# A change to a kernel

A Trainium2 kernel in raw Bass. Each change is traced through the code before it is run; then its result is given, and at the end why.

## The inputs

The reference program's inputs, by name, type and shape:

~~~text
x: float32 [8, 256, 256]
ctx_1024: float32 [8, 256, 256]
L0_attn_Wqkv: float32 [256, 768]
L0_attn_bqkv: float32 [768]
L0_attn_Wout: float32 [256, 256]
L0_attn_bout: float32 [256]
L0_xattn_Wq: float32 [256, 256]
L0_xattn_bq: float32 [256]
L0_xattn_Wk: float32 [256, 256]
L0_xattn_bk: float32 [256]
L0_xattn_Wv: float32 [256, 256]
L0_xattn_bv: float32 [256]
L0_xattn_Wo: float32 [256, 256]
L0_xattn_bo: float32 [256]
L0_ffn_W1: float32 [1024, 256]
L0_ffn_b1: float32 [1024]
L0_ffn_W2: float32 [256, 1024]
L0_ffn_b2: float32 [256]
L1_attn_W_write: float32 [256, 256]
L1_attn_W_read: float32 [256, 256]
L1_attn_decay: float32 [4]
L1_attn_log_alpha: float32 [4]
L1_xattn_W_qa: float32 [8, 256, 256]
L1_xattn_b_qa: float32 [8, 256]
L1_xattn_W_ka: float32 [8, 256, 256]
L1_xattn_b_ka: float32 [8, 256]
L1_xattn_W_va: float32 [8, 256, 256]
L1_xattn_b_va: float32 [8, 256]
L1_xattn_W_qt: float32 [8, 256, 256]
L1_xattn_b_qt: float32 [8, 256]
L1_xattn_W_kt: float32 [8, 256, 256]
L1_xattn_b_kt: float32 [8, 256]
L1_xattn_W_vt: float32 [8, 256, 256]
L1_xattn_b_vt: float32 [8, 256]
L1_xattn_W_o: float32 [8, 256, 256]
L1_xattn_b_o: float32 [8, 256]
L1_xattn_W_ffn: float32 [8, 256, 256]
L1_xattn_b_ffn: float32 [8, 256]
L1_xattn_gamma: float32 [8, 256]
L1_xattn_beta: float32 [8, 256]
L1_xattn_gating_factor: float32 [8]
L1_ffn_Wg: float32 [256, 8]
L1_ffn_bg: float32 [8]
L1_ffn_W1: float32 [8, 256, 1024]
L1_ffn_W2: float32 [8, 1024, 256]
L1_ffn_W3: float32 [8, 256, 1024]
~~~

## The kernel

This version passes the check below. Parts that the changes do not touch are left out, as marked.

~~~python
import numpy as np
import concourse.bass as bass
from concourse import mybir
from concourse.alu_op_type import AluOpType as ALU
from collections import namedtuple
from contextlib import ExitStack
F32 = mybir.dt.float32
BF16 = mybir.dt.bfloat16
I32 = mybir.dt.int32
U32 = mybir.dt.uint32
ACT = mybir.ActivationFunctionType
AX = mybir.AxisListType
# ... lines 13 to 15 left out
D = 256
NT = T // P
# ... lines 18 to 47 left out
TOPK = 2
SLOTS = 256
SHIFTS = (7, 8)
TILES = 24
TABLE = TILES
PIECES_OF_TILE = 6
ST = SLOTS // P
PAIR_TILES, SINGLE_TILES = 15, 9
SIZES = [1 if i % 2 == 0 and i // 2 < SINGLE_TILES - 1 or i == TILES - 1 else ST for i in range(TILES)]
assert TILES == PAIR_TILES + SINGLE_TILES and SIZES.count(1) == SINGLE_TILES and PAIR_TILES * ST + SINGLE_TILES >= TOK * TOPK // P + E - 1
COLUMN = [PAIR_TILES + SIZES[:i].count(1) if SIZES[i] == 1 else SIZES[:i].count(ST) for i in range(TILES)]
# ... lines 59 to 144 left out
    0x3 1x2 0x2 1x2 0x4 1x14 0x2 1x6 0x1 1x2 0x4 1x1 0x6 1x1 0x1 1x7 0x1 1x1 0x5 1x1 0x5 1x1 0x2 1x4 0x1 1x2 0x2 1x6 0x1
    1x1 0x4 1x4 0x2 1x3 0x1 1x1 0x1 1x2 0x2 1x1 0x2 1x1 0x1 1x1 0x12 1x3 0x1 1x1 0x1 1x12 0x10 1x1 0x3 1x10 0x1 1x1 0x1
    1x3 4x1 1x1 4x1 0x1 4x1 0x2 1x1 0x3 4x2 1x1 4x1 0x1 1x1 0x1 1x1 0x1 1x1 0x8 1x1 0x6 1x1 0x21 1x1 0x3 1x1 0x9 1x1 0x5
    1x8 0x3 1x18 0x7 1x2 0x20 1x1 0x2 1x9 0x7 1x12 0x3 1x32 0x1 1x7 0x1 1x2 0x2 1x3 0x2 1x1 0x2 1x1 0x2 1x2 0x1 1x2 0x3
    1x2 0x2 1x2 0x2 1x1 0x11 1x3 0x3 1x2 0x2 1x2 0x4 1x14 0x2 1x6 0x1 1x2 0x1 1x1 0x7 1x1 0x2 1x2 0x1 1x6 0x1 1x1 0x5 1x1
    0x7 1x4 0x1 1x2 0x2 1x6 0x1 1x1 0x4 1x4 0x2 1x3 0x1 1x1 0x1 1x2 0x2 1x1 0x2 1x1 0x1 1x1 0x12 1x3 0x1 1x1 0x1 1x12 0x10
    1x1 0x3 1x10 0x1 1x1 0x1 1x3 4x1 1x1 4x1 0x1 4x1 0x2 1x1 0x3 4x2 1x1 4x1 0x1 1x1 0x1 1x1 0x1 1x1 0x8 1x1 0x5 1x1 0x22
    1x1 0x3 1x1 0x9 1x1 0x5 1x8 0x2 1x18 0x28 1x2 0x2 1x10 0x7 1x12 0x3 1x32 0x1 1x7 0x1 1x2 0x2 1x3 0x2 1x1 0x2 1x1 0x2
    1x2 0x1 1x2 0x3 1x2 0x2 1x2 0x2 1x1 0x11 1x3 0x3 1x2 0x2 1x2 0x4 1x14 0x2 1x6 0x1 1x2 0x4 1x1 0x6 1x1 0x1 1x7 0x1 1x1
    0x5 1x1 0x5 1x1 0x2 1x4 0x1 1x2 0x2 1x6 0x1 1x1 0x4 1x4 0x2 1x3 0x1 1x1 0x1 1x2 0x2 1x1 0x2 1x1 0x1 1x1 0x12 1x3 0x1
    1x1 0x1 1x12 0x10 1x1 0x3 1x10 0x1 1x1 0x1 1x3 4x1 1x1 4x1 1x1 4x4 2x1 3x1""",
    "dve": """0x7 1x3 0x2 1x2 0x3 3x2 0x4 1x1 0x5 1x1 0x8 3x1 0x2 3x1 1x17 3x1 1x1 3x1 1x1 3x1 1x5 0x1 3x3 0x2 3x1 0x5 3x1 0x1 3x5
    1x1 0x4 1x2 3x1 1x5 3x1 1x4 3x1 0x1 1x2 0x5 1x4 3x1 0x5 1x1 0x41 1x8 0x2 1x2 0x1 1x8 0x1 1x2 0x1 1x26 0x1 1x3 0x1 1x1
    0x3 1x1 0x7 1x1 0x5 1x1 0x5 1x20 0x6 1x3 0x2 1x1 0x2 1x1 0x1 1x1 0x1 1x3 0x1 1x1 0x1 1x1 0x2 1x1 0x1 1x1 0x1 1x1 0x1
    1x3 0x2 1x2 0x2 1x2 0x4 1x1 0x2 1x1 0x5 1x2 0x6 1x2 0x5 1x2 0x2 1x2 0x1 1x3 0x2 1x4 0x5 1x1 0x5 1x21 0x1 1x1 0x4 1x1
    0x3 1x2 0x1 1x1 4x3 0x1 4x1 0x3 4x2 1x1 0x5 1x1 0x4 1x1 0x5 1x1 0x8 4x2 0x2 4x2 1x1 4x1 1x2 4x1 1x10 0x1 1x5 0x6 1x2
    0x1 1x1 0x1 1x1 0x3 1x1 0x7 1x5 0x19 1x1 0x1 1x16 0x22 1x1 0x4 1x9 0x2 1x2 0x1 1x8 0x1 1x2 0x1 1x26 0x1 1x3 0x1 1x1
    0x3 1x1 0x7 1x1 0x10 1x21 0x6 1x3 0x2 1x1 0x2 1x1 0x1 1x1 0x1 1x3 0x1 1x1 0x1 1x1 0x2 1x1 0x1 1x1 0x1 1x1 0x1 1x3 0x1
    1x2 0x2 1x1 0x4 1x1 0x2 1x1 0x5 1x2 0x6 1x2 0x5 1x2 0x2 1x2 0x1 1x3 0x2 1x4 0x5 1x1 0x5 1x21 0x1 1x1 0x4 1x1 0x3 1x2
    0x1 1x1 4x3 0x1 4x2 0x3 4x2 1x1 0x5 1x1 0x4 1x1 0x5 1x1 0x8 4x3 0x2 4x2 1x1 4x1 1x2 4x1 1x10 0x1 1x5 0x7 1x2 0x1 1x1
    0x2 1x1 0x7 1x1 0x1 1x5 0x19 1x1 0x1 1x16 0x5 1x1 0x21 1x9 0x2 1x2 0x1 1x8 0x1 1x2 0x1 1x26 0x1 1x3 0x1 1x1 0x3 1x1
    0x7 1x1 0x10 1x21 0x6 1x3 0x2 1x1 0x2 1x1 0x1 1x1 0x1 1x4 0x1 1x1 0x1 1x1 0x2 1x1 0x2 1x2 0x1 1x2 0x1 1x2 0x2 1x1 0x4
    1x1 0x2 1x1 0x5 1x2 0x6 1x2 0x5 1x2 0x2 1x2 0x1 1x3 0x2 1x4 0x5 1x1 0x5 1x21 0x1 1x1 0x4 1x1 0x3 1x2 0x1 1x1 4x3 0x1
    4x2 0x3 4x2 1x1 0x5 1x1 0x4 1x1 0x5 1x1 0x8 4x3 0x2 4x2 1x1 4x1 1x2 4x1 1x10 0x1 1x5 0x6 1x2 0x1 1x1 0x1 1x1 0x3 1x1
    0x7 1x5 0x19 1x1 0x1 1x16 0x22 1x1 0x4 1x9 0x2 1x2 0x1 1x8 0x1 1x2 0x1 1x26 0x1 1x3 0x1 1x1 0x3 1x1 0x7 1x1 0x10 1x21
    0x6 1x3 0x2 1x1 0x2 1x1 0x1 1x1 0x1 1x3 0x1 1x1 0x1 1x1 0x2 1x1 0x1 1x1 0x1 1x1 0x1 1x3 0x1 1x2 0x2 1x1 0x4 1x1 0x2
    1x1 0x5 1x2 0x6 1x2 0x5 1x2 0x2 1x2 0x1 1x3 0x2 1x4 0x5 1x1 0x5 1x21 0x1 1x1 0x4 1x1 0x3 1x2 0x1 1x1 4x3 1x1 4x2 1x1
    4x1 1x1 4x1 1x1 4x7 2x1""",
    "act": """0x6 3x2 0x1 1x4 0x5 3x1 1x3 0x6 1x5 0x8 1x5 0x2 1x1 0x1 1x7 0x2 1x1 0x1 1x6 0x3 1x2 0x12 1x13 0x4 1x4 0x14 1x1 0x2 1x5
    0x1 1x11 0x2 1x2 0x10 1x8 0x1 1x2 0x2 1x2 0x4 1x1 0x8 1x1 0x1 1x12 0x11 1x6 0x5 1x5 0x5 1x10 0x1 4x2 1x1 4x3 0x10 4x4
    0x1 1x2 0x5 1x3 0x8 1x5 0x9 1x4 0x2 1x2 0x1 1x8 0x2 1x6 0x7 1x15 0x4 1x4 0x14 1x1 0x2 1x5 0x1 1x11 0x2 1x2 0x10 1x8
    0x1 1x2 0x2 1x2 0x3 1x1 0x8 1x1 0x1 1x11 0x11 1x6 0x5 1x5 0x5 1x10 0x1 4x1 1x1 4x4 0x10 4x4 0x1 4x1 1x2 0x5 1x3 0x8
    1x5 0x9 1x4 0x2 1x2 0x1 1x8 0x3 1x6 0x6 1x15 0x4 1x4 0x14 1x1 0x2 1x5 0x1 1x11 0x2 1x2 0x9 1x1 0x1 1x9 0x3 1x2 0x3 1x1
    0x8 1x1 0x1 1x11 0x11 1x6 0x5 1x5 0x5 1x10 0x1 4x1 1x1 4x4 0x10 4x5 0x1 1x2 0x5 1x3 0x8 1x5 0x9 1x4 0x2 1x2 0x1 1x8
    0x2 1x6 0x7 1x15 0x4 1x4 0x14 1x1 0x2 1x5 0x1 1x11 0x2 1x2 0x10 1x8 0x1 1x2 0x2 1x2 0x3 1x1 0x8 1x1 0x1 1x11 0x11 1x6
    0x5 1x5 0x5 1x10 0x1 4x1 1x1 4x9 2x1""",
    "pool": """1x2 0x4 1x2 4x3 0x3 1x3 0x2 1x2 0x2 1x2 0x5 1x1 0x1 1x5 0x3 1x1 4x4 1x2 0x2 4x1 1x2 4x2 0x3 1x3 0x2 1x2 0x2 1x2 0x5
    1x1 0x1 1x5 0x3 1x1 4x3 1x2 0x2 4x1 1x2 4x2 0x3 1x3 0x2 1x2 0x2 1x2 0x5 1x1 0x1 1x5 0x3 1x1 4x3 1x2 0x2 4x1 1x2 4x2
    0x3 1x3 0x2 1x2 0x2 1x2 0x5 1x1 0x1 1x5 0x2 1x2 4x4 2x1 3x1""",
    "sp": """3x16 0x3 1x3 0x2 1x2 0x2 1x2 0x2 1x2 0x2 1x2 0x2 1x2 0x1 1x1 2x1""",
}
NORMS = 6
PER_BATCH = {"input_turned": 16, "input": 16, "context": 16, "stored": 16, "res": 5, "variance": NORMS, "rstd": NORMS, "normed": NORMS,
             "n_landmarks": 1, "n_half": 4, "n_neg": 1, "n_shift": 2 * PINV_ITERS, "n_zeros": 1, "n_exp2": 1, "n_a": 1, "n_answers": 1,
             "n_ones": 1,
# ... lines 190 to 196 stand in the diff
def words(kind, shape):
    n = int(np.prod(shape))
    n = n if kind == F32 else (n + 1) // 2
    return n + n % 2
def words_before(table, name):
    names = list(table)
    return words_of({n: table[n] for n in names[:names.index(name)]})
def words_of(table):
    return sum(words(kind, shape) for kind, *shape in table.values())
def carve(arena, sizes):
    at, out = 0, {}
    for name, (kind, *shape) in sizes.items():
        n = int(np.prod(shape))
        w = words(kind, shape)
        v = arena[:, at:at + w]
        if kind == BF16:
            v = v.bitcast(BF16)
        v = v[:, 0:n]
        if len(shape) == 2:
            v = v.rearrange("p (a b) -> p a b", a=shape[0])
        if len(shape) == 3:
            v = v.rearrange("p (a b c) -> p a b c", a=shape[0], b=shape[1])
        if len(shape) == 4:
            v = v.rearrange("p (a b c d) -> p a b c d", a=shape[0], b=shape[1], c=shape[2])
        out[name] = v
        at += w
    return out, at
NYSTROM = {
    "q": (F32, NC, T), "k": (F32, NC, T), "qb": (BF16, NC, T), "kb": (BF16, NC, T),
    "v": (F32, NT, H0, VW), "qs": (F32, NC, M), "ks": (F32, NC, M), "kl": (F32, NC, M),
    "qlm": (F32, NC, 2, M), "klm": (F32, NC, 2, M), "qlmb": (BF16, NC, 2, M), "klmb": (BF16, NC, 2, M),
    "mx1": (F32, GROUPS32, NT * 4), "mx3": (F32, GROUPS32, NC), "mx2": (F32, PAIRS), "sum2": (F32, PAIRS), "rs2": (F32, PAIRS),
    "neg": (BF16, 3, P), "negT": (BF16, 3, P), "ry": (F32, PAIRS),
    "a": (F32, PAIRS, M), "az": (F32, PAIRS, M + DH0), "aT": (F32, PAIRS, M), "jz": (F32, PAIRS, M + DH0),
    "jt": (F32, PAIRS, M), "wt": (F32, PAIRS, M), "g": (F32, PAIRS, ROWS32),
    "e1": (F32, GROUPS32, NC, T), "e3": (F32, GROUPS32, NT, NC * P),
}
HIGH, LOW = 0, 1
HALVES = (slice(0, M), slice(M, P))
TERMS = ((HIGH, HIGH), (HIGH, LOW), (LOW, HIGH))
SQUARE, WIDE = (F32, PAIRS, M), (F32, PAIRS, M + DH0)
PINV = {"q": {"qw": WIDE, "st": SQUARE}}
CS = [3.25 ** i for i in range(PINV_ITERS + 1)]
DILATED = {
    "qm": (F32, 2, NC, T), "k": (F32, NC, T), "qmb": (BF16, 2, NC, T), "kb": (BF16, NC, T),
# ... lines 242 to 262 left out
ROUTED = {
    "lg": (F32, NT, E), "top": (F32, NT, E), "topi": (U32, NT, E), "topf": (F32, NT, TOPK),
    "gap": (F32, NT), "exp": (F32, NT), "sum": (F32, NT), "wts": (F32, TOPK, NT), "hit": (F32, TOPK, NT, E), "selb": (BF16, NT, E),
    "rank": (F32, NT, E), "posf": (F32, TOPK, NT), "posi": (U32, TOPK, NT),
# ... lines 267 to 273 left out
ROWS = ("v0", "o0", "dv", "do", "ff2", "va", "vt", "go", "gf")
# ... lines 275 to 337 left out
def layers_programs(nc, a, shared, kept):
    ctx = ExitStack()
    with ctx:
# ... lines 341 to 345 left out
        def sem(name):
            if name not in sems:
                sems[name] = kept.enter_context(nc.semaphore(name))
            return sems[name]
        def side_by_side(name, widths, kind=F32, rows=1, room=None):
            total = sum(widths.values())
            whole = sb(name, [P, rows, total], kind) if room is None else room[:, None, 0:total]
            at, views = 0, {}
            for n, w in widths.items():
                views[n] = whole[:, :, at:at + w] if rows > 1 else whole[:, 0, at:at + w]
                at += w
            return whole, views
        slot_rows = sb_kept("slot_rows", [P, STREAMS, TOPK, NT, WIDE_ROW])
# ... lines 359 to 362 left out
        for group, names in GROUPS.items():
            whole_W[group], views = side_by_side("w_" + group, {n: MATRICES[n] for n in names}, rows=NC)
# ... lines 365 to 367 left out
        whole_rows, rows = side_by_side("rows", {n: D for n in ROWS})
# ... lines 369 to 393 left out
        psum = [ctx.enter_context(nc.psum_tensor(f"bank{i}", [P, 512], F32)) for i in range(8)]
        for s in range(STREAMS):
# ... lines 396 to 401 left out
            v["m"]["rows"] = slot_rows[:, s]
# ... lines 403 to 434 left out
        def act_setup(act):
            yield
            act.wait_ge(loaded["tables"], LOADED_TABLES)
            act.activation(small[:, 0:4], bias["decay"][:], ACT.Exp, scale=-1.0).then_inc(set_up_act, 1)
# ... lines 439 to 442 left out
            act.activation(small[:, 12:13], bias["gate"][:], ACT.Exp, scale=-1.0).then_inc(set_up_act, 1)
            for h in range(H1):
                act.activation(dec0[:, h, :], exponents, ACT.Exp, bias=bias["alpha"][:, h:h + 1],
                               scale=small[:, 8 + h:9 + h])
                act.activation(dec1[:, h, :], exponents[:, 0:P], ACT.Exp, bias=bias["alpha"][:, h:h + 1],
                               scale=small[:, 8 + h:9 + h]).then_inc(set_up_act, 1)
# ... lines 449 to 514 left out
        def pe_tokens(pe, bat, name, w, col, x, chunks=NC):
# ... lines 516 to 681 left out
        def dve_nystrom(dve, bat, link):
# ... lines 683 to 709 left out
            dve.tensor_tensor(n["v"][:, :, :, 0:DH0], b[:].rearrange("p (t h d) -> p t h d", t=NT, h=H0),
                              rows["v0"].rearrange("p (h d) -> p h d", h=H0)[:, None].to_broadcast([P, NT, H0, DH0]),
# ... lines 712 to 821 left out
        def act_nystrom(act, bat):
# ... lines 823 to 829 left out
            for m in range(NC):
                last = act.activation(n["k"][:, m, :], b[:, m * T:(m + 1) * T], ACT.Identity, bias=bias["k0"][:, m:m + 1])
# ... lines 832 to 834 left out
            act.copy(n["qb"][:], n["q"][:]).then_inc(sem(f"n_half{s}"), 1)
# ... lines 836 to 838 left out
            act.copy(n["kb"][:], n["k"][:]).then_inc(sem(f"n_half{s}"), 1)
            yield
            act.wait_ge(sem(f"n_landmarks{s}"), due("n_landmarks", bat, 1))
            act.copy(n["klmb"][:], n["klm"][:]).then_inc(sem(f"n_half{s}"), 1)
            act.copy(n["qlmb"][:], n["qlm"][:]).then_inc(sem(f"n_half{s}"), 1)
# ... lines 844 to 850 left out
            act.copy(n["negT"][:].rearrange("p a b -> p (a b)"), b[:, 0:3 * P // 2].bitcast(BF16))\
# ... lines 852 to 863 left out
            for g in range(2):
                yield
                b = bk.await_filled(act, f"n_aT_{g}")
                act.copy(n["aT"][:, 4 * g:4 * g + 4], b[:, 0:4 * M].rearrange("p (a m) -> p a m", m=M))\
                    .then_inc(bk.emptied(f"n_aT_{g}"), 1)
            yield
            for g in range(2):
                yield
                b = bk.await_filled(act, f"n_kz_{g}")
                act.copy(n["jz"][:, 4 * g:4 * g + 4], b[:, 0:4 * (M + DH0)].rearrange("p (a m) -> p a m", m=M + DH0))\
                    .then_inc(bk.emptied(f"n_kz_{g}"), 1)
            for i in range(PINV_ITERS):
# ... lines 876 to 878 left out
                for g in range(2):
                    yield
                    b = bk.await_filled(act, f"n_qw{i}_{g}")
                    act.copy(n["qw"][:, 4 * g:4 * g + 4, cols], b[:, 0:4 * width].rearrange("p (a m) -> p a m", m=width))\
# ... lines 883 to 885 left out
        def pool_nystrom(pool, bat):
# ... lines 887 to 897 left out
            if bat >= STREAMS:
                yield
                pool.wait_ge(sem(f"m_logits{s}"), due("m_logits", bat, 0))
            pool.tensor_tensor(out=v["res"][:], in0=v["x"][:], in1=rows["o0"][:, None, :].to_broadcast([P, NT, D]),
# ... lines 902 to 939 left out
        def act_norm(act, bat, name):
            s, v, bk = bat % STREAMS, st[bat], st[bat]["bk"]
            b = bk.await_filled(act, name)
            act.copy(x_of(bat), b[:].rearrange("p (c t) -> p c t", c=NC)).then_inc(bk.emptied(name), 1)
# ... lines 944 to 1076 left out
        def dve_dilated(dve, bat, link):
# ... lines 1078 to 1089 left out
            for u in range(2):
                own = n["v"][:, 0].rearrange("p t (e u w) -> p t e u w", u=2, w=ROWS32)[:, :, :, u, u * DH0:(u + 1) * DH0]
                last = dve.tensor_tensor(own, b[:].rearrange("p (t e u d) -> p t e u d", t=NT, u=2, d=DH0)[:, :, :, u],
                                         rows["dv"].rearrange("p (e u d) -> p e u d", u=2, d=DH0)[:, None, :, u]
# ... lines 1094 to 1159 left out
        def act_dilated(act, bat):
# ... lines 1161 to 1164 left out
            for m in range(NC):
                last = act.activation(n["k"][:, m, :], b[:, m * T:(m + 1) * T], ACT.Identity, bias=bias["dk"][:, m:m + 1])
# ... lines 1167 to 1169 left out
            act.copy(n["qmb"][:], n["qm"][:]).then_inc(sem(f"d_high{s}"), 1)
            yield
            bk.await_emptied(act, "d_k")
            act.copy(n["kb"][:], n["k"][:]).then_inc(sem(f"d_high{s}"), 1)
            yield
            b = bk.await_filled(act, "d_negT")
            act.copy(n["negT"][:].rearrange("p a b -> p (a b)"), b[:, 0:P].bitcast(BF16)).then_inc(bk.emptied("d_negT"), 1)
# ... lines 1177 to 1188 left out
            act.copy(n["coef"][:, 0:NC * T], b[:]).then_inc(bk.emptied("d_coef0"), 1)
            yield
            b = bk.await_filled(act, "d_coef12")
            act.copy(n["coef"][:, NC * T:], b[:, 0:NC * (P + M)]).then_inc(bk.emptied("d_coef12"), 1)
            yield
            b = bk.await_filled(act, "d_xT")
            act.copy(v["f"]["xb"][:, HIGH].rearrange("p c t -> p (c t)"), b[:]).then_inc(sem(f"f_half{s}"), 1)
        def pool_dilated(pool, bat):
# ... lines 1197 to 1200 left out
            pool.tensor_tensor(out=v["res"][:], in0=v["x"][:], in1=rows["do"][:, None, :].to_broadcast([P, NT, D]),
# ... lines 1202 to 1246 left out
        def act_ffn(act, bat):
# ... lines 1248 to 1250 left out
            for i in range(FC // 2):
# ... lines 1252 to 1259 left out
                act.copy(n["hb"][:, HIGH, 2 * i:2 * i + 2, :], n["h"][:, 2 * i:2 * i + 2, :]).then_inc(sem(f"f_high{s}"), 1)
# ... lines 1261 to 1277 left out
        def pool_ffn(pool, bat):
# ... lines 1279 to 1281 left out
            pool.tensor_tensor(out=v["res"][:], in0=v["x"][:], in1=rows["ff2"][:, None, :].to_broadcast([P, NT, D]),
# ... lines 1283 to 1321 left out
        def act_memory(act, bat):
# ... lines 1323 to 1326 left out
            act.copy(n["v"][:].rearrange("p t d -> p (t d)"), b[:]).then_inc(bk.emptied("r_v"), 1)
            yield
            b = bk.await_filled(act, "r_r")
            act.copy(n["r"][:].rearrange("p c t -> p (c t)"), b[:]).then_inc(bk.emptied("r_r"), 1)
# ... lines 1331 to 1440 left out
        def dve_gated(dve, bat, link):
# ... lines 1442 to 1454 left out
            for i, k in enumerate(("va", "vt")):
                yield
                b = bk.await_filled(dve, "g_" + k)
                dve.tensor_tensor(n["v"][:, 2 * i:2 * i + 2, :], b[:].rearrange("p (t d) -> p t d", t=NT),
                                  rows[k][:, None, :].to_broadcast([P, NT, D]), ALU.add).then_inc(bk.emptied("g_" + k), 1)
# ... lines 1460 to 1492 left out
            dve.tensor_tensor(n["f"][:], b[:].rearrange("p (t d) -> p t d", t=NT),
                              rows["gf"][:, None, :].to_broadcast([P, NT, D]), ALU.add).then_inc(bk.emptied("g_ffn"), 1)
# ... lines 1495 to 1499 left out
        def act_gated(act, bat):
# ... lines 1501 to 1503 left out
            def high(i):
                act.wait_ge(sem(f"g_sum{s}"), due("g_sum", bat, i + 1))
                act.copy(n["hb"][:, i], n["sum"][:, i].rearrange("p c t -> p (c t)"))\
                    .then_inc(sem(f"g_high{s}"), 1)
            for i, (key, _, scale) in enumerate(ROPES):
# ... lines 1509 to 1516 left out
                for m in range(NC):
                    last = act.activation(n["feat"][:, i % 2, m, :], b[:, m * T:(m + 1) * T], ACT.Identity,
                                          bias=bias[key][:, m:m + 1], scale=scale)
# ... lines 1520 to 1527 left out
            act.copy(n["negT"][:].rearrange("p a b -> p (a b)"), b[:, 0:P].bitcast(BF16)).then_inc(bk.emptied("g_negT"), 1)
# ... lines 1529 to 1538 left out
            for c in range(NC):
                last = act.activation(n["nT"][:, c, :], b[:, c * T:(c + 1) * T], ACT.Identity,
                                      bias=bias["beta"][:, c:c + 1], scale=bias["gamma"][:, c:c + 1])
            last.then_inc(bk.emptied("g_nT"), 1)
        def pool_gated(pool, bat):
# ... lines 1544 to 1547 left out
            pool.tensor_tensor(out=v["res"][:], in0=v["x"][:], in1=rows["go"][:, None, :].to_broadcast([P, NT, D]),
# ... lines 1549 to 1601 left out
                yield
                st[0]["bk"].await_done(sp, name)
                rooms = a["slots"][i * share * SLOTS:(i + 1) * share * SLOTS, :].rearrange("(n s) d -> n (s d)", s=SLOTS)
                sp.dma_start(rooms, a["C_empty"].rearrange("s d -> (s d)")[None].to_broadcast([share, SLOTS * WIDE_ROW]))\
                    .then_inc(sem("cleared"), 16)
            sp.dma_start(a["y"][TOK:TOK + SLOTS, :], a["C_empty"][:, 0:D]).then_inc(sem("cleared"), 16)
        def routed(bat, at):
            return place(bat, 422) + 1 + 9 * (bat % STREAMS) + 0.4 * at
        def pe_router(pe, bat):
            s, v, bk = bat % STREAMS, st[bat], st[bat]["bk"]
            n = v["m"]
            yield
            keep_busy(pe, bat, "m_xT")
            pe.wait_ge(sem(f"normed{s}"), due("normed", bat, 1 + 5))
            pe_transposes(pe, bat, "m_xT", v["y"])
            yield
            bk.await_emptied(pe, "m_xT")
            b = bk.claim(pe, "m_route")
            for t in range(NT):
                for c in range(NC):
                    last = pe.matmul(b[:, t * E:(t + 1) * E], n["xT"][:, c, t * P:(t + 1) * P], W["wg"][:, c, :],
                                     start=c == 0, stop=c == NC - 1)
            last.then_inc(sem(f"m_logits{s}"), 1)
            yield
            pe.wait_ge(sem(f"m_chosen{s}"), due("m_chosen", bat, 1))
            tri, onesb = consts["tri"], consts["onesb"]
            pe.matmul(b[:, 2 * E:3 * E], tri, n["selb"][:, 0, :], start=True, stop=True)
            pe.matmul(b[:, 3 * E:4 * E], tri, n["selb"][:, 1, :], start=True, stop=False)
            pe.matmul(b[:, 3 * E:4 * E], onesb, n["selb"][:, 0, :], start=False, stop=True)
            pe.matmul(b[:, 4 * E:5 * E], onesb, n["selb"][:, 0, :], start=True, stop=False)
            pe.matmul(b[:, 4 * E:5 * E], onesb, n["selb"][:, 1, :], start=False, stop=True).then_inc(bk.filled("m_route"), 1)
        def act_router(act, bat):
            s, v, bk = bat % STREAMS, st[bat], st[bat]["bk"]
            n = v["m"]
            yield
            b = bk.await_filled(act, "m_xT")
            act.copy(v["res"][:].rearrange("p t d -> p (t d)"), b[:]).then_inc(bk.emptied("m_xT"), 1)
            yield
            act.wait_ge(sem(f"m_gap{s}"), due("m_gap", bat, 1))
            act.activation(n["exp"][:], n["gap"][:], ACT.Exp).then_inc(sem(f"m_exp{s}"), 1)
            yield
            act.wait_ge(sem(f"m_weights{s}"), due("m_weights", bat, 1))
            if bat >= STREAMS:
                yield
# ... lines 1646 to 1655 stand in the diff
            n = v["m"]
            yield
            dve.wait_ge(sem(f"m_logits{s}"), due("m_logits", bat, 1))
            if bat >= STREAMS:
                yield
                dve.wait_ge(sem(f"m_sent{s}"), due("m_sent", bat, 0))
            b = bk.turn["m_route"][0]
            link(dve.tensor_tensor(n["lg"][:], b[:, 0:NT * E].rearrange("p (t e) -> p t e", e=E),
                                   bias["bg"][:, None, :].to_broadcast([P, NT, E]), ALU.add))
            for t in range(NT):
                last = dve.max(n["top"][:, t, :], n["lg"][:, t, :])
            link(last)
            dve.tensor_tensor(n["gap"][:], n["top"][:, :, 1], n["top"][:, :, 0], ALU.subtract).then_inc(sem(f"m_gap{s}"), 1)
            for t in range(NT):
                last = dve.max_index(n["topi"][:, t, :], n["top"][:, t, :], n["lg"][:, t, :])
            link(last)
            link(dve.tensor_copy(n["topf"][:], n["topi"][:, :, 0:TOPK]))
            for k in range(TOPK):
                last = dve.tensor_tensor(n["hit"][:, k], n["topf"][:, :, k, None].to_broadcast([P, NT, E]),
                                         consts["eids"][:, None, :].to_broadcast([P, NT, E]), ALU.is_equal)
            link(last)
            dve.tensor_tensor(n["selb"][:], n["hit"][:, 0], n["hit"][:, 1], ALU.add).then_inc(sem(f"m_chosen{s}"), 1)
            yield
            dve.wait_ge(sem(f"m_exp{s}"), due("m_exp", bat, 1))
            link(dve.tensor_scalar(n["sum"][:], n["exp"][:], 1.0, None, ALU.add))
            link(dve.reciprocal(n["wts"][:, 0, :], n["sum"][:]))
            dve.tensor_tensor(n["wts"][:, 1, :], n["exp"][:], n["wts"][:, 0, :], ALU.mult).then_inc(sem(f"m_weights{s}"), 1)
            yield
            bk.await_filled(dve, "m_route")
            if bat:
                yield
                dve.wait_ge(sem("m_run"), bat)
            link(dve.tensor_tensor(n["rank"][:], b[:, 2 * E:4 * E].rearrange("p (t e) -> p t e", e=E),
                                   run[:, None, :].to_broadcast([P, NT, E]), ALU.add))
            dve.tensor_tensor(run[:], run[:], b[:, 4 * E:5 * E], ALU.add).then_inc(sem("m_run"), 1)
            yield
            dve.wait_ge(sem("m_run"), bat + 1)
            for k in range(TOPK):
                last = dve.tensor_tensor(n["hit"][:, k], n["hit"][:, k], n["rank"][:], ALU.mult)
            last.then_inc(bk.emptied("m_route"), 1)
            yield
            bk.await_emptied(dve, "m_route")
            link(dve.tensor_reduce(n["posf"][:].rearrange("p k t -> p (k t)"), n["hit"][:].rearrange("p k t e -> p (k t) e"),
                                   axis=AX.X, op=ALU.add))
            dve.tensor_copy(n["posi"][:], n["posf"][:]).then_inc(sem(f"m_positions{s}"), 1)
        def pool_router(pool, bat):
            s, v = bat % STREAMS, st[bat]
            n = v["m"]
            yield
            tails = n["rows"][:, :, :, D:].rearrange("p k t i -> p k t i")
            if bat < STREAMS:
                yield
                pool.wait_ge(set_up, ALL_TERNARY)
                own = consts["ids"][:, s * NT:(s + 1) * NT]
                for k in range(TOPK):
                    last = pool.tensor_copy(tails[:, k], own[:, :, None].to_broadcast([P, NT, IDS]))
            else:
                yield
                pool.wait_ge(sem(f"m_sent{s}"), due("m_sent", bat, 0))
                for k in range(TOPK):
                    last = pool.tensor_tensor(out=tails[:, k], in0=tails[:, k],
                                              in1=consts["next_ids"][:, :, None].to_broadcast([P, NT, IDS]), op=ALU.add)
            last.then_inc(sem(f"m_ids{s}"), 1)
            yield
            if bat == 0:
# ... lines 1721 to 1730 stand in the diff
            t, _ = carve(e_room[:], {"c0": (F32, E), "ci": (F32, 3, E), "cf": (F32, 2, E), "part": (F32, E, E), "cum": (F32, 2, E),
                                     "pairs": (F32, E), "single": (F32, E), "step": (F32, E), "room": (F32, 2, E),
                                     "past": (F32, TABLE, E), "kept": (F32, TABLE, E), "start": (F32, 3, TABLE)})
            c0, cf, part, cum, pairs, single, step, room, past, kept, start = (t[n] for n in (
                "c0", "cf", "part", "cum", "pairs", "single", "step", "room", "past", "kept", "start"))
            ci = t["ci"].bitcast(I32)
            jids, jrows, upto = consts["jids"], consts["jrows"], consts["upto"].rearrange("p (a b) -> p a b", a=E)
            own = (slice(0, PAIR_TILES), slice(PAIR_TILES, TABLE))
            over = lambda v: v[:, None, :].to_broadcast([P, E, E])
            link(dve.scalar_tensor_tensor(c0[:], run[:], float(P - 1), consts["bases"], ALU.add, ALU.subtract))
            link(dve.tensor_copy(ci[:, 0, :], c0[:]))
            for k in range(2):
                last = dve.tensor_scalar(ci[:, 1 + k, :], ci[:, 0, :], SHIFTS[k], None, ALU.arith_shift_right)
            link(last)
            link(dve.tensor_copy(cf[:], ci[:, 1:3, :]))
            link(dve.tensor_tensor(part[:], over(cf[:, 1, :]), upto, ALU.mult))
            link(dve.tensor_reduce(cum[:, 0, :], part[:], axis=AX.X, op=ALU.add))
            link(dve.tensor_scalar(cum[:, 0, :], cum[:, 0, :], float(PAIR_TILES), None, ALU.min))
            dve.tensor_copy(pairs[:, 0:1], cum[:, 0, 0:1])
            link(dve.tensor_tensor(pairs[:, 1:E], cum[:, 0, 1:E], cum[:, 0, 0:E - 1], ALU.subtract))
            dve.tensor_scalar(step[:, E - 1:E], pairs[:, E - 1:E], -1.0, None, ALU.mult)
            dve.tensor_tensor(step[:, 0:E - 1], pairs[:, 1:E], pairs[:, 0:E - 1], ALU.subtract)
            dve.tensor_scalar(room[:, 0, :], pairs[:], -float(SLOTS), float(TOK), ALU.mult, ALU.add)
            link(dve.scalar_tensor_tensor(single[:], pairs[:], -2.0, cf[:, 0, :], ALU.mult, ALU.add))
            dve.tensor_tensor(part[:], over(single), upto, ALU.mult)
            link(dve.tensor_scalar(step[:], step[:], float(SLOTS), float(TOK), ALU.mult, ALU.add))
            dve.tensor_reduce(cum[:, 1, :], part[:], axis=AX.X, op=ALU.add)
            link(dve.scalar_tensor_tensor(room[:, 1, :], single[:], -float(P), step[:], ALU.mult, ALU.add))
            for k, cols in enumerate(own):
                last = dve.tensor_tensor(past[:, cols], jids[:, cols, None].to_broadcast([P, cols.stop - cols.start, E]),
                                         cum[:, k, None, :].to_broadcast([P, cols.stop - cols.start, E]), ALU.is_ge)
            link(last)
            for k, cols in enumerate(own):
                dve.tensor_tensor(kept[:, cols], past[:, cols], room[:, k, None, :].to_broadcast([P, cols.stop - cols.start, E]), ALU.mult)
            link(dve.tensor_reduce(start[:, 0], past[:], axis=AX.X, op=ALU.add))
            link(dve.tensor_reduce(start[:, 1], kept[:], axis=AX.X, op=ALU.add))
            dve.tensor_scalar(start[:, 0], start[:, 0], float(E - 1), None, ALU.min)
            link(dve.tensor_tensor(start[:, 2], jrows, start[:, 1], ALU.add))
            link(dve.tensor_scalar(start[:, 2, own[1]], start[:, 2, own[1]], room[:, 0, 0:1], float(TOK), ALU.subtract, ALU.add))
            link(dve.tensor_scalar(start[:, 2], start[:, 2], float(E * TOK), None, ALU.min))
            dve.tensor_copy(shared["expert"][:], start[:, 0])
            dve.tensor_copy(shared["row"][:], start[:, 2]).then_inc(sem("table"), 1)
        def routers(router, *args):
            for bat in range(BATCH):
                yield from router(*args[:1], bat, *args[1:])
# ... lines 1776 to 1815 left out
            for s in range(STREAMS):
                engine.wait_ge(sem(f"m_sent{s}"), due("m_sent", BATCH, 0))
        def await_table(engine):
            engine.wait_ge(sem("table"), 1)
        return Layers(sp_layers, pe_layers, dve_layers, act_layers, pool_layers, await_table, await_tokens_stored, await_rows_sent, psum)
Experts = namedtuple("Experts", "sp pe dve act pool")
def experts_programs(nc, a, shared, kept, layers):
    def sb(name, shape, dt=F32):
        return kept.enter_context(nc.sbuf_tensor(name, shape, dt))
    def sem(name):
        return kept.enter_context(nc.semaphore(name))
    ident = shared["ident"]
    z = sb("m_z", [P, TT, D])
    bank = layers.psum
    FE = HF // P
    raw = [[sb(f"e_raw{u}_{q}", [P, 1024]) for q in range(PIECES_OF_TILE)] for u in range(2)]
    xT_whole, h_whole = sb("e_xT_whole", [P, NC, P]), sb("e_h_whole", [P, FE, P])
    w13 = [sb(f"e_w13_{u}", [P, 2, 2, NC, HF], BF16) for u in range(2)]
    w2 = [sb(f"e_w2_{u}", [P, 2, FE, D], BF16) for u in range(2)]
    xe = [sb(f"e_x{u}", [P, ST, WIDE_ROW]) for u in range(2)]
    ids_next = [sb(f"e_ids_next{u}", [P, ST], U32) for u in range(2)]
    ids = [sb(f"e_ids{u}", [P, ST], U32) for u in range(2)]
    xeT = [sb(f"e_xT{u}", [P, 2, NC, SLOTS], BF16) for u in range(2)]
    h32 = [sb(f"e_h32_{b}", [P, SLOTS]) for b in range(4)]
    h = [sb(f"e_h{u}", [P, 2, FE, SLOTS], BF16) for u in range(2)]
    silu = [sb(f"e_silu{b}", [P, SLOTS]) for b in range(4)]
    yo = [sb(f"e_y{u}", [P, ST, D]) for u in range(2)]
    raw_in = [[sem(f"e_raw{u}_{q}") for q in range(4)] + [sem(f"e_raw{u}_late")] * 2 for u in range(2)]
    landed = lambda i, q: (16 if q < 4 else 32) * nth(i)
    split_high, split_low = sem("e_weights_high"), sem("e_weights_low")
    xl = [sem(f"e_rows{u}") for u in range(2)]
    tf, th = sem("e_turned"), sem("e_turned_high")
    te = [sem(f"e_turned_low{u}") for u in range(2)]
    hf, sd, hr = sem("e_hidden"), sem("e_silu"), sem("e_gated")
    hh, hl = sem("e_hidden_high"), sem("e_hidden_low")
    yf, ye = sem("e_answer"), sem("e_answer_sbuf")
    ys = [sem(f"e_added{u}") for u in range(2)]
    kept_ids, moved = sem("e_ids_kept"), sem("e_ids_moved")
    nth = lambda i: i // 2 + 1
    column = lambda i, f: FE * i + f + 1
    paired = lambda i: i < TILES and SIZES[i] == ST
    pair = lambda i: SIZES[:i].count(ST)
    parted = lambda i, f: FE * pair(i) + f + 1
    order_of_splits = []
    for i in range(TILES):
# ... lines 1861 to 1866 stand in the diff
        return w2[pair(i) % 2][:, part, 4 * (q - 4):4 * (q - 3), :].rearrange("p f d -> p (f d)")
    SPLIT_BESIDE, LATE = {1: 0, 3: 1, 5: 2, 7: 3}, (4, 5)
    def pool_experts(pool):
        def keep(i):
            u = i % 2
            pool.wait_ge(te[u], nth(i))
            pool.tensor_copy(ids_next[u][:, 0:SIZES[i]], xe[u][:, 0:SIZES[i], D]).then_inc(kept_ids, 1)
        def move(i):
            u = i % 2
            pool.wait_ge(kept_ids, i + 1)
# ... lines 1877 to 1885 stand in the diff
        keep(1)
        move(0)
        for i in range(TILES):
            if i + 2 < TILES:
                pool.wait_ge(moved, i + 1)
                keep(i + 2)
            if i:
                pool.wait_ge(ys[(i - 1) % 2], added(i - 1))
            if i + 1 < TILES:
                move(i + 1)
            add(i)
    def sp_experts(sp):
        def rows(i):
            u = i % 2
            row = sp.value_load(shared["row"][0:1, COLUMN[i]:COLUMN[i] + 1], min_val=0, max_val=E * TOK)
            if i >= 2:
                sp.wait_ge(kept_ids, i - 1)
            sp.dma_start(xe[u][:, 0:SIZES[i], :], a["slots"][bass.ds(row, SIZES[i] * P), :].rearrange("(t p) d -> p t d", p=P))\
                .then_inc(xl[u], 16)
        def weights(i, which):
            e = sp.value_load(shared["expert"][0:1, COLUMN[i]:COLUMN[i] + 1], min_val=0, max_val=E - 1)
            u = i % 2
            for q in which:
                if i >= 2 and paired(i - 2):
                    sp.wait_ge(split_low, done_pieces(i - 2, q))
                elif i >= 2 and q < 4:
                    sp.wait_ge(hf, column(i - 2, FE - 1))
                elif i >= 2:
                    sp.wait_ge(yf, i - 1)
                name, own = (("E1", "E1", "E3", "E3", "E2", "E2")[q], q % 2)
                sp.dma_start(raw[u][q][:], a[name][bass.ds(e, 1), :, own * 1024:(own + 1) * 1024].rearrange("o p n -> (o p) n"))\
                    .then_inc(raw_in[u][q], 16)
        layers.await_table(sp)
        weights(0, (0, 1))
        layers.await_tokens_stored(sp)
        layers.await_rows_sent(sp)
        rows(0)
        weights(0, (2, 3))
        rows(1)
        weights(1, (0, 1, 2, 3))
        weights(0, (4, 5))
        for i in range(TILES):
            if i + 2 < TILES:
                rows(i + 2)
            if i + 2 < TILES:
                weights(i + 2, (0, 1, 2, 3))
            if i + 1 < TILES:
                weights(i + 1, (4, 5))
    def pe_experts(pe):
        def turned(i):
            u = i % 2
            pe.wait_ge(xl[u], 16 * nth(i))
            if i >= 2:
                pe.wait_ge(te[u], nth(i - 2))
            for c in range(NC):
                for t in range(SIZES[i]):
                    last = pe.transpose(bank[4 + u][:, c * SLOTS + t * P:c * SLOTS + (t + 1) * P],
                                        xe[u][:, t, c * P:(c + 1) * P], ident[:])
            last.then_inc(tf, 1)
        def hidden(i):
            u, k, wide = i % 2, pair(i) % 2, SIZES[i] * P
            pe.wait_ge(te[u], nth(i))
            if paired(i):
                pe.wait_ge(split_low, done_pieces(i, 3))
            elif i:
                for q in range(4):
                    pe.wait_ge(raw_in[u][q], landed(i, q))
            for f in range(FE):
                b = f % 4
                if i or f >= 4:
                    pe.wait_ge(hr, column(i, f) - 4)
                for col, which in ((0, 0), (SLOTS, 1)):
                    if paired(i):
                        terms = [(w13[k][:, wp, which, c, f * P:(f + 1) * P], xeT[u][:, xp, c, :])
                                 for c in range(NC) for wp, xp in TERMS]
                    else:
                        terms = [(raw[u][2 * which + c][:, f * P:(f + 1) * P], xT_whole[:, c, :]) for c in range(NC)]
                    for j, (w, x) in enumerate(terms):
                        if i == 0 and f == 0:
                            pe.wait_ge(raw_in[0][2 * which + j], landed(0, 2 * which + j))
                        last = pe.matmul(bank[b][:, col:col + wide], w, x, start=j == 0, stop=j == len(terms) - 1)
                last.then_inc(hf, 1)
# ... lines 1968 to 1974 stand in the diff
            else:
                pe.wait_ge(hr, column(i, FE - 1))
                for q in (4, 5):
                    pe.wait_ge(raw_in[u][q], landed(i, q))
            for t in range(SIZES[i]):
                if paired(i):
                    terms = [(h[k][:, hp, f, t * P:(t + 1) * P], w2[k][:, wp, f, :]) for f in range(FE) for hp, wp in TERMS]
                else:
# ... lines 1983 to 1989 stand in the diff
        for i in range(TILES):
            if i + 1 < TILES:
                hidden(i + 1)
            if i + 2 < TILES:
                turned(i + 2)
            answer(i)
    def act_experts(act):
        def split(i, q):
            act.wait_ge(raw_in[i % 2][q], landed(i, q))
            act.copy(piece(HIGH, i, q), raw[i % 2][q][:]).then_inc(split_high, 1)
        def turned(i):
            u, wide = i % 2, SIZES[i] * P
            act.wait_ge(tf, i + 1)
            x = bank[4 + u][:].rearrange("p (c s) -> p c s", c=NC)[:, :, 0:wide]
            if paired(i):
                act.copy(xeT[u][:, HIGH], x).then_inc(th, 1)
            else:
                act.copy(xT_whole[:], x).then_inc(te[u], 1)
        def high(i, f):
            b = f % 4
            act.wait_ge(hr, column(i, f))
            act.copy(h[pair(i) % 2][:, HIGH, f, :], h32[b][:]).then_inc(hh, 1)
        def hidden(i):
            wide = SIZES[i] * P
            for f in range(FE):
                b = f % 4
                act.wait_ge(hf, column(i, f))
                act.activation(silu[b][:, 0:wide], bank[b][:, 0:wide], ACT.Silu).then_inc(sd, 1)
                if f and paired(i):
                    high(i, f - 1)
                if f in SPLIT_BESIDE and paired(i + 1):
                    split(i + 1, SPLIT_BESIDE[f])
            if paired(i):
# ... lines 2023 to 2031 stand in the diff
        for i in range(TILES):
            if i + 1 < TILES:
                hidden(i + 1)
            if i + 2 < TILES:
                turned(i + 2)
            if paired(i + 1):
                for q in LATE:
                    split(i + 1, q)
            answer(i)
    def dve_experts(dve):
        def split(i, q):
            dve.wait_ge(split_high, done_pieces(i, q))
            dve.tensor_tensor(piece(LOW, i, q), raw[i % 2][q][:], piece(HIGH, i, q), ALU.subtract).then_inc(split_low, 1)
        def turned(i):
            u = i % 2
            dve.wait_ge(th, pair(i) + 1)
            dve.tensor_tensor(xeT[u][:, LOW], bank[4 + u][:].rearrange("p (c s) -> p c s", c=NC), xeT[u][:, HIGH], ALU.subtract)\
                .then_inc(te[u], 1)
        def low(i, f):
            b, k = f % 4, pair(i) % 2
            dve.wait_ge(hh, parted(i, f))
            dve.tensor_tensor(h[k][:, LOW, f, :], h32[b][:], h[k][:, HIGH, f, :], ALU.subtract)\
                .then_inc(hl, 1)
        def hidden(i):
            wide = SIZES[i] * P
            for f in range(FE):
                b = f % 4
                dve.wait_ge(sd, column(i, f))
                gated = h32[b][:] if paired(i) else h_whole[:, f, :]
                dve.tensor_tensor(gated, bank[b][:, SLOTS:SLOTS + wide], silu[b][:, 0:wide], ALU.mult)\
                    .then_inc(hr, 1)
                if f and paired(i):
                    low(i, f - 1)
                if f in SPLIT_BESIDE and paired(i + 1):
                    split(i + 1, SPLIT_BESIDE[f])
            if paired(i):
                low(i, FE - 1)
        turned(1)
        hidden(0)
        for i in range(TILES):
            if i + 1 < TILES:
                hidden(i + 1)
            if paired(i + 2):
                turned(i + 2)
            if paired(i + 1):
# ... lines 2077 to 2115 left out
    def sp_final(sp):
        for i in (TILES - 2, TILES - 1):
# ... lines 2118 to 2126 left out
    def act_final(act):
        for i in range(EIGHTHS):
            act.wait_ge(shifted, i + 1)
            for t in range(i * q, (i + 1) * q):
                last = act.activation(z[:, t, :], z[:, t, :], ACT.Identity, scale=rstd[:, t:t + 1], bias=shifts[:, t:t + 1])
# ... lines 2132 to 2227 left out
~~~

## The check

Each version is built for the chip and then run in the instruction-level simulator with its race detector on. The run must end, and the outputs must be finite and agree with the reference within bounds. A version can fail by a data race, a semaphore race, a deadlock, NaN or inf, wrong values, a read of memory that it has not written, or a refusal by the build. The simulator fills memory that was never written with NaN and refuses most reads of bytes that still belong to an earlier tile.

## Change 1, to the kernel above

~~~diff
--- before.py
+++ after.py
@@ -190,7 +190,7 @@
              "d_high": 2, "d_neg": 1, "d_values": 2, "d_o": 1, "d_zeros": 1, "d_logs": 1, "d_weights": 2,
              "g_high": 4, "g_zeros": 1, "g_neg": 1, "g_cos": 4, "g_sum": 4,
              "f_half": 1, "f_high": 4, "f_low": 4,
-             "m_logits": 1, "m_gap": 1, "m_exp": 1, "m_weights": 1, "m_chosen": 1, "m_ids": 1, "m_scaled": 1, "m_positions": 1,
+             "m_logits": 1, "m_gap": 1, "m_exp": 1, "m_weights": 1, "m_chosen": 1, "m_ids": 1, "m_scaled": TOPK * NT, "m_positions": 1,
              "m_sent": 16 * TOPK * NT, "doubled": 1}
 def due(name, bat, count):
     return bat // STREAMS * PER_BATCH[name] + count
@@ -1646,10 +1646,10 @@
                 act.wait_ge(sem(f"m_sent{s}"), due("m_sent", bat, 0))
             for k in range(TOPK):
                 for t in range(NT):
-                    last = act.activation(n["rows"][:, k, t, 0:D], v["y"][:, t, :], ACT.Identity, scale=n["wts"][:, k, t:t + 1])
-            last.then_inc(sem(f"m_scaled{s}"), 1)
-            yield
-            act.wait_ge(sem(f"m_scaled{s}"), due("m_scaled", bat, 1))
+                    act.activation(n["rows"][:, k, t, 0:D], v["y"][:, t, :], ACT.Identity, scale=n["wts"][:, k, t:t + 1])\
+                        .then_inc(sem(f"m_scaled{s}"), 1)
+            yield
+            act.wait_ge(sem(f"m_scaled{s}"), due("m_scaled", bat, TOPK * NT))
             act.activation(v["y"][:], v["y"][:], ACT.Identity, scale=2.0).then_inc(sem(f"doubled{s}"), 1)
         def dve_router(dve, bat, link):
             s, v, bk = bat % STREAMS, st[bat], st[bat]["bk"]
@@ -1721,10 +1721,10 @@
                 yield
                 pool.wait_ge(sem("cleared"), 16 * (len(CLEARED_AFTER) + 1))
             pool.wait_ge(sem(f"m_ids{s}"), due("m_ids", bat, 1))
-            pool.wait_ge(sem(f"m_scaled{s}"), due("m_scaled", bat, 1))
             pool.wait_ge(sem(f"m_positions{s}"), due("m_positions", bat, 1))
             for k in range(TOPK):
                 for t in range(NT):
+                    pool.wait_ge(sem(f"m_scaled{s}"), due("m_scaled", bat, k * NT + t + 1))
                     pool.indirect_dma_start(out=a["slots"], out_offset=bass.IndirectOffsetOnAxis(n["posi"][:, k, t:t + 1], 0),
                                             in_=n["rows"][:, k, t, :], in_offset=None).then_inc(sem(f"m_sent{s}"), 16)
         def dve_table(dve, link):
@@ -1861,6 +1861,8 @@
         order_of_splits += [(i + 1, q) for q in range(4) if paired(i + 1)] + [(i, q) for q in (4, 5) if paired(i)]
     done_pieces = lambda i, q: order_of_splits.index((i, q)) + 1
     added = lambda i: 16 * sum(SIZES[i % 2:i + 1:2])
+    HALVED = max(i for i in range(TILES) if SIZES[i] == ST)
+    answered = lambda i, t: i + 1 + (i > HALVED or (i == HALVED and t == ST - 1))
     def piece(part, i, q):
         if q < 4:
             return w13[pair(i) % 2][:, part, q // 2, q % 2, :]
@@ -1877,9 +1879,9 @@
             pool.tensor_copy(ids[u][:, 0:SIZES[i]], ids_next[u][:, 0:SIZES[i]]).then_inc(moved, 1)
         def add(i):
             u = i % 2
-            pool.wait_ge(ye, i + 1)
             pool.wait_ge(moved, i + 1)
             for t in range(SIZES[i]):
+                pool.wait_ge(ye, answered(i, t if i == HALVED else SIZES[i] - 1))
                 pool.indirect_dma_start(out=a["x5"], out_offset=bass.IndirectOffsetOnAxis(ids[u][:, t:t + 1], 0),
                                         in_=yo[u][:, t, :], in_offset=None, compute_op=ALU.add).then_inc(ys[u], 16)
         keep(0)
@@ -1968,7 +1970,7 @@
         def answer(i):
             u, k = i % 2, pair(i) % 2
             if i >= 2:
-                pe.wait_ge(ye, i - 1)
+                pe.wait_ge(ye, answered(i - 2, SIZES[i - 2] - 1))
             if paired(i):
                 pe.wait_ge(hl, parted(i, FE - 1))
                 pe.wait_ge(split_low, done_pieces(i, 5))
@@ -1983,7 +1985,8 @@
                     terms = [(h_whole[:, f, :], raw[u][4 + f // 4][:, f % 4 * D:(f % 4 + 1) * D]) for f in range(FE)]
                 for j, (x, w) in enumerate(terms):
                     last = pe.matmul(bank[6 + u][:, t * D:(t + 1) * D], x, w, start=j == 0, stop=j == len(terms) - 1)
-            last.then_inc(yf, 1)
+                if i == HALVED or t == SIZES[i] - 1:
+                    last.then_inc(yf, 1)
         turned(0)
         turned(1)
         hidden(0)
@@ -2023,9 +2026,14 @@
                 high(i, FE - 1)
         def answer(i):
             u = i % 2
-            act.wait_ge(yf, i + 1)
             act.wait_ge(moved, i + 1)
-            act.copy(yo[u][:, 0:SIZES[i], :].rearrange("p t d -> p (t d)"), bank[6 + u][:, 0:SIZES[i] * D]).then_inc(ye, 1)
+            if i == HALVED:
+                for t in range(ST):
+                    act.wait_ge(yf, answered(i, t))
+                    act.copy(yo[u][:, t, :], bank[6 + u][:, t * D:(t + 1) * D]).then_inc(ye, 1)
+            else:
+                act.wait_ge(yf, answered(i, SIZES[i] - 1))
+                act.copy(yo[u][:, 0:SIZES[i], :].rearrange("p t d -> p (t d)"), bank[6 + u][:, 0:SIZES[i] * D]).then_inc(ye, 1)
         turned(0)
         turned(1)
         hidden(0)
~~~

### Trace

1. The diff, hunk by hunk.
- `PER_BATCH`: `"m_scaled"` goes from 1 to `TOPK * NT` increments per batch.
- `act_router`: each of the scaling activations into `n["rows"][:, k, t, 0:D]` increments `m_scaled{s}`; the wait before doubling `v["y"]` uses the full count.
- `pool_router`: the single `m_scaled` wait becomes one wait per indirect DMA, at `k * NT + t + 1`.
- New names `HALVED` and `answered(i, t)`.
- `pool_experts.add`: the `ye` wait moves into the `t` loop.
- `pe_experts.answer`: the `ye` wait uses `answered`; for tile `HALVED` each `t` increments `yf`. Banks 6 and 7.
- `act_experts.answer`: for `HALVED`, two copies from `bank[6 + u]` into `yo[u]`, each with its own `yf` wait and `ye` increment.

2. `m_scaled`, counts. `m_route` uses columns `2 * E:3 * E` and `3 * E:4 * E` for the two token tiles, so NT = 2 and TOPK * NT = 4. For bat in the first turn, the base is 0: ACT brings the semaphore to 1, 2, 3, 4 in the order (k,t) = (0,0), (0,1), (1,0), (1,1). Pool waits for 0*2+0+1 = 1, then 2, 3, 4, in the same order. For the next batch on that stream the base is 4 and the waits are 5 to 8. Each DMA reads `n["rows"][:, k, t, :]`, and the increment rides on the activation that wrote it. The Trainium skill's PSUM page says increments attached to an engine instruction fire on completion, and that ScalarE's queue is strict FIFO, so value 3 means the first three have finished.

3. Can a later batch's increments satisfy an earlier wait? Before scaling, ACT does `act.wait_ge(sem(f"m_sent{s}"), due("m_sent", bat, 0))`, so all four sends of the earlier batch on that stream are complete, hence Pool is past all four waits. The tails in `rows[..., D:]` are covered by the kept `m_ids` wait, and the row numbers by the kept `m_positions` wait. The doubling in place waits for 4, so all four reads of `v["y"]` are done. The number of `yield`s in `act_router` stays the same, which matters if the run-length tables count them. This part closes on the ACT `m_sent` wait. Readers of `m_scaled` in left-out lines cannot be seen.

4. `SIZES` by hand. Even i with i // 2 < 8 gives 0, 2, ..., 14 as single; 23 is single. All others are pairs: 1, 3, ..., 13 and 15 to 22, which is 7 + 8 = 15. So HALVED = 22, u = 0, bank 6. `answered(0, 0)` = 1; `answered(13, 1)` = 14; `answered(22, 0)` = 23; `answered(22, 1)` = 24; `answered(23, 0)` = 25.

5. `yf` and `ye` counts. PE brings `yf` to 1 per tile through tile 21 (value 22), then 23 and 24 for tile 22, then 25 for tile 23. ACT waits for the same: 22 for tile 21, 23 and 24 for tile 22, 25 for tile 23. `ye` follows identically. Pool in `add(13)` waits for `answered(13, 1)` = 14 twice; in `add(22)` it waits for 23 before t = 0 and 24 before t = 1; in `add(23)` for 25. PE in `answer(22)` waits for `answered(20, 1)` = 21, in `answer(23)` for `answered(21, 1)` = 22. Nothing waits on a value that is never reached.

6. Is the unchanged `sp.wait_ge(yf, i - 1)` in `weights` hurt by the extra increment? It applies only where tile i - 2 is single, so i = 2, ..., 16 at the largest, since i - 2 = 23 does not occur. Values stay at or below 15, where the numbering is unchanged. It closes there.

7. Reuse of `yo[0]` at tile 22: ACT waits for `moved` at 23, Pool issues `move(22)` only after `pool.wait_ge(ys[(i - 1) % 2], added(i - 1))` at loop i = 21, which is tile 20. So the adds that read `yo[0]` have finished. `ys` keeps its 16 per DMA.

8. Bank 6 during tile 22. PE runs, for t = 0, the matmuls into `bank[6 + u][:, t * D:(t + 1) * D]`, columns 0:256 with D = 256. Its last one now increments `yf` to 23. PE then goes straight on to t = 1, columns 256:512 of the same tensor `[P, 512]` F32. 512 fp32 values are 2 KiB, one bank exactly. There is no wait between the two t passes.

9. What does ACT do meanwhile? `act.wait_ge(yf, answered(i, t))` for t = 0 passes at 23, and `act.copy(yo[u][:, t, :], bank[6 + u][:, t * D:(t + 1) * D])` reads columns 0:256 of bank 6 over all 128 partitions. Bytes are disjoint from PE's current writes, so by address nothing overlaps. The bank is the same, and so are all four quadrants. The Trainium skill's PSUM page says that a TensorE write and a ScalarE read on one bank and quadrant at once raise a collision, also at disjoint columns, and that colliding reads return wrong data.

10. Does timing or any other wait keep them apart? PE's t = 1 pass has three terms per f; `FE` is 8, as `raw[u][4 + f // 4]` with q 4 and 5 shows, so 24 matmuls of 256 columns. At 2.4 GHz each takes over 100 ns, so the pass lasts over 2.5 us. ACT's other wait, `moved` at 23, follows the adds of tile 20, two tiles earlier. ACT has only `hidden(23)` ahead of it, as PE has, and `paired(23)` is false so no splits. The copy of 256 columns therefore normally falls inside PE's t = 1 pass. No semaphore makes PE wait for `ye` at 23 before t = 1: its only `ye` wait in `answer(22)` is for 21.

11. Was this order present before? The removed form had `last.then_inc(yf, 1)` after both t passes, so ACT read a finished bank. Elsewhere on the printed lines one bank passes between engines in turn: DVE reads `bank[b][:, SLOTS:...]` only after `sd`, and `bank[4 + u]` only after `th`. The new tile-22 path alone lacks such an order.

12. The t = 1 `start=True` clears written-bits in the bank, not data, and t = 0 is complete by then, so the values of t = 0 are not overwritten. The copy operands are legal: PSUM read, SBUF fp32 write, shape [P, 256] on both sides.

13. Weighing. The `m_scaled` split and all counts close. The remaining fault is ACT reading the low half of bank 6 while PE writes its high half at tile 22, unordered and very probably simultaneous. The forecast is a PSUM bank conflict reported as a data race; a pass remains possible only if the detector goes by exact bytes rather than by bank.

Verdict before the run: it fails with a data race (chance of passing: 24 in 100).

### Result

The version failed with a data race.

~~~text
PsumBankConflict: PSUM bank conflict (core 0): Activation READ(bank6) and the earlier PE WRITE(bank6) both use PSUM bank 6, partitions 0-31, and nothing orders them: the earlier instruction is PE instruction #12392 and engine Activation is only synchronized with PE instructions through #12372.
Prior Instruction I-17174 :  PE Matmult out=[dt.float32@bank6_set+256:[[512, 128], [1, 256]]] in=[dt.bfloat16@e_w2_0_set+3584:[[4096, 128], [1, 256]], dt.bfloat16@e_h0_set+1664:[[4096, 128], [1, 128]]] start_tensor_calc=False stop_tensor_calc=False tile_size=(128, 128) tile_position=(0, 0) 
Current Instruction I-24685 : ACT TensorCopy wait:S[e_answer]>=23 out=[dt.float32@e_y0_set:[[512, 128], [1, 256]]] in=[dt.float32@bank6_set:[[512, 128], [1, 256]]]  update:S[e_answer_sbuf]++1
~~~

## Trying a fix

Steps 8 to 10 found it. The prior PE matmul writes bank6 at +256, twentieth of the t = 1 pass (#12392); ACT's wait for `e_answer` 23 covers PE through #12372. The halves need separate banks: bank 4 is idle after `turned(22)`, and waiting instead would serialize them.

~~~diff
--- before.py
+++ after.py
@@ -1864,4 +1864,5 @@
     HALVED = max(i for i in range(TILES) if SIZES[i] == ST)
     answered = lambda i, t: i + 1 + (i > HALVED or (i == HALVED and t == ST - 1))
+    answer_bank = lambda i, t: bank[(4 if i == HALVED and t else 6) + i % 2]
     def piece(part, i, q):
         if q < 4:
@@ -1985,5 +1986,5 @@
                     terms = [(h_whole[:, f, :], raw[u][4 + f // 4][:, f % 4 * D:(f % 4 + 1) * D]) for f in range(FE)]
                 for j, (x, w) in enumerate(terms):
-                    last = pe.matmul(bank[6 + u][:, t * D:(t + 1) * D], x, w, start=j == 0, stop=j == len(terms) - 1)
+                    last = pe.matmul(answer_bank(i, t)[:, t * D:(t + 1) * D], x, w, start=j == 0, stop=j == len(terms) - 1)
                 if i == HALVED or t == SIZES[i] - 1:
                     last.then_inc(yf, 1)
@@ -2031,5 +2032,5 @@
                 for t in range(ST):
                     act.wait_ge(yf, answered(i, t))
-                    act.copy(yo[u][:, t, :], bank[6 + u][:, t * D:(t + 1) * D]).then_inc(ye, 1)
+                    act.copy(yo[u][:, t, :], answer_bank(i, t)[:, t * D:(t + 1) * D]).then_inc(ye, 1)
             else:
                 act.wait_ge(yf, answered(i, SIZES[i] - 1))
~~~

ACT reads bank 6 while PE fills bank 4, and reads bank 4 only at `yf` 24. Bank 4's earlier readers in `turned(22)` finish before PE's `te[0]` wait in `hidden(22)`, which precedes `answer(22)`; no `turned(24)` exists. Counts and space stay as they were. The remaining risk is a left-out final step that uses bank 4, or a later fault that this one hid; both seem unlikely. Chance of passing: 88 in 100.

The patched version passed the check.

The run confirms that the two halves of tile 22 no longer meet in one bank and that bank 4 is free for the second; the patched version was not run on a chip. It cures the fault without a new wait, keeps the early copy of the first half, and gives up nothing of the change. Whether a left-out line also uses bank 4 cannot be read from the printed code; for that point only the passing run speaks.

## Why change 1 failed

The deciding rule is in the Trainium skill's PSUM page: two engines must be kept apart by bank and quadrant, and disjoint columns of one bank do not help. Before the change, `yf` rose only after both halves, and PE's next answer into that bank waited on `ye`, so ACT's copy never met a write to its bank.

The hazard is real on the chip too: that page reports an error status and mostly wrong data for such reads when they collide.

The trace in hindsight. Steps 8 to 10 decided it, and they hold.

Step 13's doubt, that the detector might go by "exact bytes rather than by bank", is settled: the message objects although the columns differ. The closing of the `m_scaled` split in steps 2 and 3 agrees with the patched version, which keeps that split and passed. Step 3 noted that left-out readers of `m_scaled` could not be seen. NT = 2 in step 2 was inferred from the printed column layout.

To carry over. When a change lets two engines touch PSUM at the same time, as here where ScalarE copies one part of a result while TensorE computes the rest, check that what they touch lies in different banks (or quadrants), not merely in different columns.
